# A change to a kernel

A Trainium2 kernel in raw Bass. Each change is traced through the code before it is run; then its result is given, and at the end why.

## The inputs

From the reference program:

~~~python
kernel_name = 'mk_flamingo_gated_d1_seqx_r2_1c6727'
~~~

The reference program's inputs, by name, type and shape:

~~~text
x: float32 [4, 1024, 512]
ctx_1024: float32 [4, 64, 512]
g_xattn: float32 [1]
g_ffn: float32 [1]
L0_xattn_w_q: float32 [512, 1024]
L0_xattn_w_k: float32 [512, 1024]
L0_xattn_w_v: float32 [512, 1024]
L0_xattn_w_o: float32 [1024, 512]
L0_ffn_w_gate: float32 [1536, 512]
L0_ffn_w_up: float32 [1536, 512]
L0_ffn_w_down: float32 [512, 1536]
~~~

## The kernel

This version passes the check below. Parts that the changes do not touch are left out, as marked.

~~~python
from contextlib import ExitStack
import concourse.bass as bass
from concourse import mybir
F32 = mybir.dt.float32
F32R = mybir.dt.float32r
I16 = mybir.dt.int16
U16 = mybir.dt.uint16
ALU = mybir.AluOpType
ACT = mybir.ActivationFunctionType
X = mybir.AxisListType.X
RMAX = bass.bass_isa.ReduceOp.max
P = 128
B, S, H = 4, 1024, 512
CK = 64
HEADS, HD = 16, 64
INNER = HEADS * HD
I = 1536
TOK = B * S
KT = H // P
PAIRS = HEADS // 2
IT = I // P
QT = TOK // P
BQ = S // P
FT = TOK // 512
BLK = 32
NBLK = 512 // BLK
LN_EPS = 1e-5
TINY = 1e-12
QMAX = 32767.0
SIG_ONE = 65536.0
SCALE = HD ** -0.5
LEAD = {}
def at(sem, base, n):
    assert n + LEAD[sem.name] >= 1, (sem.name, n)
    return sem, base + (n + LEAD[sem.name])
def head_starts(pool, sems):
    for s in sems:
        if LEAD[s.name]:
            pool.sem_inc(s, LEAD[s.name])
def flamingo_block(nc, x, ctx, g_xattn, g_ffn, w_q, w_k, w_v, w_o, w_gate, w_up, w_down, out):
# ... lines 41 to 43 left out
    wsc = [[nc.dram_tensor(f"w{n}_{part}", (P, IT * 512), F32).ap() for part in ("hi", "lo")]
           for n in ("gate", "up", "down")]
    x1_d = nc.dram_tensor("x1_d", (TOK, H), F32).ap()
    xn_d = nc.dram_tensor("xn_d", (TOK, H), F32).ap()
    x_d = [nc.dram_tensor(f"xs{part}_d", (FT, P, KT * 512), F32).ap() for part in ("h", "l")]
    gate_d = nc.dram_tensor("gate_d", (QT, P, IT * P), F32).ap()
    up_d = nc.dram_tensor("up_d", (QT, P, IT * P), F32).ap()
# ... lines 51 to 53 left out
    with ExitStack() as top:
        phase_sems = []
        def sb(scope, name, shape, dt):
            return scope.enter_context(nc.sbuf_tensor(name, shape, dt))
        def pb(scope, name, n=512):
            return scope.enter_context(nc.psum_tensor(name, [P, n], F32))
        def sem(name, lead=0):
            s = nc.alloc_semaphore(name=name)
            LEAD[s.name] = lead
            phase_sems.append(s)
            return s
        def lasting(name):
            s = nc.alloc_semaphore(name=name)
            LEAD[s.name] = 0
            return s
        def release_sems():
            nc.clear_and_free_semaphores(phase_sems)
            nc.all_engine_barrier()
            phase_sems.clear()
# ... lines 73 to 88 left out
        with ExitStack() as ff:
            W = [sb(ff, f"W{part}", [P, IT, 512], F32R) for part in ("h", "l")]
            w_in = [[sem(f"w_{n}_in{c}") for c in range(4)] for n in ("gate", "up", "down")]
            x_pair = [[sb(ff, f"xp{part}{n}", [P, KT, 512], F32R) for part in ("h", "l")] for n in range(2)]
            first_u = [sem(f"x_u_in{n}") for n in range(2)]
            load_w = [lambda eng, c, d=d, s=s: load_weights(eng, W, d, s, c) for d, s in zip(wsc, w_in)]
# ... lines 95 to 100 left out
ROUNDS = 4
def load_weights(eng, W, d, w_in, c):
    for part, src in zip(W, d):
        eng.dma_start(part[:, 3 * c:3 * c + 3, :].bitcast(F32),
                      src.rearrange("p (i k) -> p i k", k=512)[:, 3 * c:3 * c + 3, :]).then_inc(w_in[c], 16)
class Jobs:
    def __init__(self, mk, ph, tag, R, NJ, bank):
        nc, sb, pb, sem, _ = mk
        self.R, self.NJ = R, NJ
# ... lines 110 to 117 left out
        self.bank = bank
# ... lines 119 to 124 left out
def blocks(ap):
    return ap.rearrange("p (b k) -> p b k", k=BLK)
def spread(ap):
    return ap.unsqueeze(2).to_broadcast([P, NBLK, BLK])
def job_load(sp, J, i, q, src):
    sp.wait_ge(*at(J.deq_done, J.R * i, q - J.NJ + 1))
    sp.sem_inc(J.apart, 1)
    sp.dma_start(J.w[q % J.NJ][:, :], src).then_inc(J.loaded[q % J.NJ], 16)
def job_scale(dve, J, i, q):
    n = q % J.NJ
    dve.wait_ge(*at(J.loaded[n], 16 * (J.R // J.NJ) * i, 16 * (q // J.NJ + 1)))
    dve.tensor_reduce(J.mx[:, n, :], blocks(J.w[n][:, :]), X, ALU.max, apply_absolute_value=True).then_inc(J.max_done, 1)
    dve.wait_ge(*at(J.max_done, J.R * i, q + 1))
    dve.tensor_scalar(J.s[:, n, :], J.mx[:, n, :], 1.0 / 7.0, TINY, ALU.mult, ALU.max).then_inc(J.scale_done, 1)
    dve.wait_ge(*at(J.scale_done, J.R * i, q + 1))
    dve.reciprocal(J.inv[:, n, :], J.s[:, n, :]).then_inc(J.inv_done, 1)
def job_divide(pool, J, i, q):
    n = q % J.NJ
    pool.wait_ge(*at(J.inv_done, J.R * i, q + 1))
    pool.tensor_tensor(blocks(J.w[n][:, :]), blocks(J.w[n][:, :]), spread(J.inv[:, n, :]), ALU.mult).then_inc(J.div_done, 1)
def job_integer(dve, J, i, q):
    n = q % J.NJ
    dve.wait_ge(*at(J.div_done, J.R * i, q + 1))
    dve.tensor_scalar(J.q[n][:, :], J.w[n][:, :], 1.0, None, ALU.mult).then_inc(J.int_done, 1)
    dve.wait_ge(*at(J.int_done, J.R * i, q + 1))
    dve.wait_ge(*at(J.turned, J.R * i, q - J.NJ + 1))
    dve.tensor_tensor(blocks(J.d[n][:, :]), blocks(J.q[n][:, :]), spread(J.s[:, n, :]), ALU.mult).then_inc(J.deq_done, 1)
def job_turn(pe, J, i, q, ident):
    n, m = q % J.NJ, q % len(J.bank)
    pe.wait_ge(*at(J.lo_done, J.R * i, q - len(J.bank) + 1))
    pe.wait_ge(*at(J.deq_done, J.R * i, q + 1))
    for kt in range(4):
        mm = pe.transpose(J.bank[m][:, kt * P:(kt + 1) * P], J.d[n][:, kt * P:(kt + 1) * P], ident[:, :])
    mm.then_inc(J.turned, 1)
def job_hi(act, J, i, q):
    n, m = q % J.NJ, q % len(J.bank)
    act.wait_ge(*at(J.stored[n], 32 * (J.R // J.NJ) * i, 32 * (q // J.NJ)))
    act.wait_ge(*at(J.turned, J.R * i, q + 1))
    act.activation(J.hi[n][:, :], J.bank[m][:, :], ACT.Copy).then_inc(J.hi_done, 1)
def job_lo(dve, J, i, q):
    n, m = q % J.NJ, q % len(J.bank)
    dve.wait_ge(*at(J.stored[n], 32 * (J.R // J.NJ) * i, 32 * (q // J.NJ)))
    dve.wait_ge(*at(J.hi_done, J.R * i, q + 1))
    dve.tensor_tensor(J.lo[n][:, :], J.bank[m][:, :], J.hi[n][:, :].bitcast(F32), ALU.subtract).then_inc(J.lo_done, 1)
def job_store(sp, J, i, q, dsts):
    n = q % J.NJ
    sp.wait_ge(*at(J.lo_done, J.R * i, q + 1))
    for part, dst in zip((J.hi[n], J.lo[n]), dsts):
        src = part[:, :].bitcast(F32)
        if len(dst.shape) == 3:
            src = src.rearrange("p (i h) -> p i h", h=P)
        sp.dma_start(dst, src).then_inc(J.stored[n], 16)
def by_input(w, r, c):
    return [d[:, bass.ds(r * (3 * 512) + c * 512, 512)] for d in w]
def diagonal(act, t, bd, b, done):
    for a in range(2):
        rows = slice(a * 64, a * 64 + 64)
        act.activation(bd[rows, :, a * 64:a * 64 + 64], t[rows, :, bass.ds(CK * b, CK)], ACT.Copy).then_inc(done, 1)
def front_phase(mk, xf, cf, weights, g_xattn, g_ffn, w_src, w_dst, x1_d, xn_d, ident, mask, half, xmx, cols):
# ... lines 184 to 186 left out
    with ExitStack() as ph:
# ... lines 188 to 198 left out
        pTh = sb(ph, "pTh", [P, INNER], F32R)
# ... lines 200 to 212 left out
        pT = pb(ph, "pT", 1024)
        pX = pb(ph, "pX")
        pO = pb(ph, "pO")
        JB = 4
        J = Jobs(mk, ph, "pj", JB, 2, [pX])
        with ExitStack() as early:
            wk = sb(early, "wk", [P, KT, INNER], F32)
            wv = sb(early, "wv", [P, KT, INNER], F32)
            wq = sb(early, "wq", [P, KT, INNER], F32)
            cx = sb(early, "cx", [P, 2, H], F32)
            cT = sb(early, "cT", [P, KT, B * CK], F32)
        Ah = sb(ph, "Ah", [P, KT, INNER], F32R)
        Al = sb(ph, "Al", [P, KT, INNER], F32R)
# ... lines 226 to 234 left out
        (stats_done, mean_done, eps_done, rstd_done, xn_done, xT_ps, xh_done, xl_done,
         s_ps, max_done, sub_done, exp_done, sum_done, rec_done, prob_done,
         o_ps, x1_done, stats2_done, mean2_done, eps2_done, rstd2_done, x2_done, x2max_done) = (sem(n, 8) for n in
            """stats mean eps rstd xn xT_ps xh xl s_ps max sub exp sum rec prob
               o_ps x1 stats2 mean2 eps2 rstd2 x2 x2max""".split())
        pT_ps, pTh_done, pTl_done = (sem(n, 16) for n in ("pT_ps", "pTh", "pTl"))
        kbd_set, vbd_set = sem("kbd_set"), sem("vbd_set")
        apart_p = sem("apart_p")
        masked, apart, sx_red, sx_spread, sx_scale = (sem(n) for n in ("masked", "apart", "sx_red", "sx_spread", "sx_scale"))
        ch_ps, ch_hi, ch_lo = sem("ch_ps"), sem("ch_hi"), sem("ch_lo", 2)
# ... lines 245 to 247 left out
        NCH = 16
        HC = INNER // 2
        def schedule(eng, step):
            for k in range(-2, 3):
                step(0, k, lambda j: j >= 0, False)
            with eng.Fori(0, B - 1) as b:
                for k in range(3, BQ + 3):
                    step(b, k, lambda j: True, True)
            for k in range(3, BQ + 3):
                step(B - 1, k, lambda j: j < BQ, False)
        def matrices(k, have):
            if k in (0, 1):
                return k, 0
            if k in (BQ, BQ + 1) and have(k):
                return k - BQ, 1
            return None, 0
        def job_at(k, jobs, delay):
            q = k - 3 - delay
            return q if jobs and 0 <= q < JB else None
        def job_src(b, q):
            q, b = q % JB, b + q // JB
            return w_src[q][bass.ds(b % 3, 1), :, :].rearrange("a p k -> (a p) k")
        def job_dst(b, q):
            return [d[:, bass.ds(q * (3 * 512) + b * 512, 512)] for d in w_dst]
        halves = [slice(h * 512, h * 512 + 512) for h in range(2)]
        def part(s, b, j, h):
            return at(s, 2 * BQ * b, 2 * j + h + 1)
        def tile(s, b, j):
            return at(s, BQ * b, j + 1)
        @block.sync
        def _(sp):
            def load(w, d, s, r):
                sp.dma_start(w[:, :, r * HC:(r + 1) * HC],
                             d.rearrange("(t p) n -> p t n", p=P)[:, :, r * HC:(r + 1) * HC]).then_inc(s[r], 16)
            def load_x(j):
                sp.dma_start(xin[j][:, :], xf[j * P:(j + 1) * P, :]).then_inc(x_in[j], 16)
# ... lines 284 to 298 left out
            def step(b, k, have, jobs):
# ... lines 300 to 308 left out
                q = job_at(k, jobs, 2)
                if q is not None:
                    job_store(sp, J, b, q, job_dst(b, q))
                q = job_at(k, jobs, 1)
                if q is not None:
                    job_load(sp, J, b, q + J.NJ, job_src(b, q + J.NJ))
            schedule(sp, step)
# ... lines 316 to 321 left out
        def _(pool):
# ... lines 323 to 334 left out
            def rstd(b, j, mv_, rs_, mean_s, eps_s, rstd_s, used):
                n = j % 2
                pool.wait_ge(*tile(mean_s, b, j))
                pool.wait_ge(*tile(used, b, j - 2))
                pool.tensor_tensor(rs_[:, n, 0:1], mv_[:, n, 1:2], half[:, 1:2], ALU.add).then_inc(eps_s, 1)
                pool.wait_ge(*at(eps_s, 2 * BQ * b, 2 * j + 1))
                pool.tensor_tensor(rs_[:, n, 1:2], rs_[:, n, 0:1], half[:, 0:1], ALU.pow).then_inc(eps_s, 1)
                pool.wait_ge(*at(eps_s, 2 * BQ * b, 2 * j + 2))
                pool.sem_inc(apart_p, 1)
                pool.tensor_scalar(rs_[:, n, 2:3], mv_[:, n, 0:1], rs_[:, n, 1:2], -1.0, ALU.mult, ALU.mult).then_inc(rstd_s, 1)
            def step(b, k, have, jobs):
# ... lines 346 to 355 left out
                q = job_at(k, jobs, 0)
                if q is not None:
                    job_divide(pool, J, b, q)
            schedule(pool, step)
        @block.scalar
        def _(act):
            act.dma_start(RAW_X, g_xattn.unsqueeze(0).to_broadcast([P, 1])).then_inc(g_in, 16)
            act.dma_start(RAW_F, g_ffn.unsqueeze(0).to_broadcast([P, 1])).then_inc(g_in, 16)
            def normal(b, j, to, src, mv_, rs_, done):
                n = j % 2
                act.activation(to[n][:, :], src[:, :], ACT.Identity, bias=rs_[:, n, 2:3], scale=rs_[:, n, 1:2]).then_inc(done, 1)
            def step(b, k, have, jobs):
                which, ahead = matrices(k, have)
                if k == 5 and have(BQ):
                    diagonal(act, kT, kbd, b + 1, kbd_set)
                    diagonal(act, vT, vbd, b + 1, vbd_set)
                if have(k - 2):
                    j = k - 2
                    act.wait_ge(*tile(o_ps, b, j - 1))
                    for h, cs in enumerate(halves):
                        act.wait_ge(*part(pT_ps, b, j, h))
                        act.activation(pTh[:, cs], pT[:, cs], ACT.Copy).then_inc(pTh_done, 1)
                q = job_at(k, jobs, 2)
                if q is not None:
                    job_hi(act, J, b, q)
                def exponentials():
                    if have(k - 1):
                        j = k - 1
                        act.wait_ge(*tile(sub_done, b, j))
                        act.activation(pr[j % 2][:, :], pr[j % 2][:, :], ACT.Exp).then_inc(exp_done, 1)
                def high():
                    if have(k + 1):
                        j = k + 1
                        act.wait_ge(*tile(xT_ps, b, j))
                        act.wait_ge(*tile(s_ps, b, j - 2))
                        act.activation(xh[j % 2][:, :], pX[:, :], ACT.Copy).then_inc(xh_done, 1)
                def normals():
                    if have(k - 3):
                        j = k - 3
                        act.wait_ge(*tile(rstd2_done, b, j))
                        act.wait_ge(*at(x2_out[j % 2], 8 * BQ * b, 16 * (j // 2)))
                        act.wait_ge(*tile(x2max_done, b, j - 2))
                        normal(b, j, x2, x1[j % 2], mv2, rs2, x2_done)
                    if have(k + 2) and k + 2 >= 2:
                        j = k + 2
                        act.wait_ge(*tile(rstd_done, b, j))
                        act.wait_ge(*tile(xT_ps, b, j - 2))
                        normal(b, j, xn, xin[j % BQ], mv, rs, xn_done)
                if which != 0:
                    exponentials()
                    high()
                for n in range(8) if which is not None else ():
                    if which == 0 and n == 2:
                        exponentials()
                    act.wait_ge(*at(ch_ps, NCH * b, NCH * ahead + 8 * which + n + 1))
                    if which == 0:
                        act.activation(Ah[:, n // 2, (n % 2) * 512:(n % 2 + 1) * 512], pT[:, (n % 2) * 512:(n % 2 + 1) * 512],
                                       ACT.Copy, scale=SCALE).then_inc(ch_hi, 1)
                    else:
                        act.activation(Vh[:, n, :], pT[:, (n % 2) * 512:(n % 2 + 1) * 512], ACT.Copy).then_inc(ch_hi, 1)
                if which == 0:
                    high()
                normals()
            def copied(dst, src, ready, count, done):
                act.wait_ge(ready, count)
                act.activation(dst.rearrange("p a b -> p (a b)"), src, ACT.Copy).then_inc(done, 1)
# ... lines 422 to 443 left out
        def _(dve):
            def chunk_low(b, ahead, which, n):
                dve.wait_ge(*at(ch_hi, NCH * b, NCH * ahead + 8 * which + n + 1))
                bank = pT[:, (n % 2) * 512:(n % 2 + 1) * 512]
                if which == 0:
                    cs = slice((n % 2) * 512, (n % 2 + 1) * 512)
                    dve.scalar_tensor_tensor(out=Al[:, n // 2, cs], in0=bank, scalar=SCALE, in1=Ah[:, n // 2, cs].bitcast(F32),
                                             op0=ALU.mult, op1=ALU.subtract).then_inc(ch_lo, 1)
                else:
                    dve.tensor_tensor(Vl[:, n, :], bank, Vh[:, n, :].bitcast(F32), ALU.subtract).then_inc(ch_lo, 1)
            def scores_down(b, j):
                n = j % 2
                s3 = pS[n][:, :].rearrange("p (h c) -> p h c", c=CK)
                p3 = pr[n][:, :].rearrange("p (h c) -> p h c", c=CK)
                dve.wait_ge(*tile(s_ps, b, j))
                dve.wait_ge(*part(pT_ps, b, j - 2, 1))
                src = s3
                if j % BQ == 0:
                    dve.tensor_tensor(p3, s3, mask[:, :].unsqueeze(1).to_broadcast([P, HEADS, CK]), ALU.add).then_inc(masked, 1)
                    dve.wait_ge(masked, b + (j // BQ + 1))
                    src = p3
                dve.tensor_reduce(smx[:, n, :], src, X, ALU.max).then_inc(max_done, 1)
                dve.wait_ge(*tile(max_done, b, j))
                dve.tensor_tensor(p3, src, smx[:, n, :].unsqueeze(2).to_broadcast([P, HEADS, CK]), ALU.subtract).then_inc(sub_done, 1)
            def statistics(b, j):
                n = j % 2
                dve.wait_ge(*at(x_in[j % BQ], 16 * b, 16 * (j // BQ + 1)))
                dve.wait_ge(*tile(mean_done, b, j - 2))
                dve.bn_stats(st[:, n, :], xin[j % BQ][:, :]).then_inc(stats_done, 1)
                dve.wait_ge(*tile(stats_done, b, j))
                dve.wait_ge(*tile(xn_done, b, j - 2))
                dve.sem_inc(apart, 1)
                dve.bn_aggr(mv[:, n, :], st[:, n, :]).then_inc(mean_done, 1)
            def residual(b, j):
                n = j % 2
                dve.wait_ge(*tile(o_ps, b, j))
                dve.wait_ge(*at(x1_out[n], 8 * BQ * b, 16 * (j // 2)))
                dve.wait_ge(*tile(x2_done, b, j - 2))
                dve.scalar_tensor_tensor(out=x1[n][:, :], in0=pO[:, :], scalar=TG_X, in1=xin[j % BQ][:, :],
                                         op0=ALU.mult, op1=ALU.add).then_inc(x1_done, 1)
                dve.wait_ge(*tile(x1_done, b, j))
                dve.bn_stats(st2[:, n, :], x1[n][:, :]).then_inc(stats2_done, 1)
                dve.wait_ge(*tile(stats2_done, b, j))
                dve.sem_inc(apart, 1)
                dve.bn_aggr(mv2[:, n, :], st2[:, n, :]).then_inc(mean2_done, 1)
            def sums(b, j):
                n = j % 2
                dve.wait_ge(*tile(exp_done, b, j))
                dve.tensor_reduce(ssum[:, n, :], pr[n][:, :].rearrange("p (h c) -> p h c", c=CK), X, ALU.add).then_inc(sum_done, 1)
                dve.wait_ge(*tile(sum_done, b, j))
                dve.wait_ge(*tile(prob_done, b, j - 2))
                dve.reciprocal(srec[:, n, :], ssum[:, n, :]).then_inc(rec_done, 1)
            def largest(b, j):
                dve.wait_ge(*tile(x2_done, b, j))
                dve.tensor_reduce(xmx[:, bass.ds(BQ * b + j, 1)], x2[j % 2][:, :], X, ALU.max,
                                  apply_absolute_value=True).then_inc(x2max_done, 1)
            def step(b, k, have, jobs):
                which, ahead = matrices(k, have)
                chunks = [lambda n=n: chunk_low(b, ahead, which, n) for n in range(8)] if which is not None else []
                def some(n):
                    for _ in range(min(n, len(chunks))):
                        chunks.pop(0)()
                if have(k - 2):
                    j = k - 2
                    for h, cs in enumerate(halves):
                        dve.wait_ge(*part(pTh_done, b, j, h))
                        dve.tensor_tensor(pTl[:, cs], pT[:, cs], pTh[:, cs].bitcast(F32), ALU.subtract).then_inc(pTl_done, 1)
                q = job_at(k, jobs, 2)
                if q is not None:
                    job_lo(dve, J, b, q)
                early = which is not None or not have(BQ)
                if early and have(k - 3):
                    residual(b, k - 3)
                if have(k - 1):
                    scores_down(b, k - 1)
                if not early and have(k - 3):
                    residual(b, k - 3)
                q = job_at(k, jobs, 1)
                if q is not None:
                    job_integer(dve, J, b, q)
                if which == 0:
                    some(2)
                if have(k + 2) and k + 2 >= 2:
                    statistics(b, k + 2)
                some(2 if which == 0 else 1)
                q = job_at(k, jobs, 0)
                if q is not None:
                    job_scale(dve, J, b, q)
                if have(k - 1):
                    sums(b, k - 1)
                some(2 if which == 0 else 3)
                if which == 0:
                    some(8)
                if have(k + 1):
                    j = k + 1
                    dve.wait_ge(*tile(xh_done, b, j))
                    dve.wait_ge(*tile(s_ps, b, j - 2))
                    dve.tensor_tensor(xl[j % 2][:, :], pX[:, :], xh[j % 2][:, :].bitcast(F32), ALU.subtract).then_inc(xl_done, 1)
                some(2)
                if have(k - 3):
                    largest(b, k - 3)
                some(8)
            for j in range(2):
                statistics(0, j)
            schedule(dve, step)
            dve.wait_ge(*at(x2max_done, 0, QT))
            dve.tensor_reduce(T0, xmx[:, :], X, ALU.max).then_inc(sx_red, 1)
            dve.wait_ge(sx_spread, 1)
            dve.tensor_reduce(T1, pX[:, 0:P], X, ALU.max).then_inc(sx_scale, 1)
            dve.wait_ge(sx_scale, 1)
            dve.tensor_scalar(S_X, T1, 1.0 / QMAX, TINY, ALU.mult, ALU.max).then_inc(sx_scale, 1)
            dve.wait_ge(sx_scale, 2)
            dve.reciprocal(INV_X, S_X).then_inc(sx_scale, 1)
            dve.wait_ge(sx_scale, 3)
        @block.tensor
        def _(pe):
            def chunk(b, ahead, which, n):
                pe.wait_ge(*at(ch_lo, NCH * b, NCH * ahead + 8 * which + n - 1))
                bank = pT[:, (n % 2) * 512:(n % 2 + 1) * 512]
                if which == 0:
                    if n == 0:
                        pe.wait_ge(kbd_set, 2 * b + 2 * ahead + 2)
                    for q in range(4):
                        pair = (n % 2) * 4 + q
                        mm = pe.matmul(bank[:, q * P:(q + 1) * P], wqT[:, pair, (n // 2) * P:(n // 2 + 1) * P],
                                       kbd[:, pair, :], start=True, stop=True)
                else:
                    if n == 0:
                        pe.wait_ge(vbd_set, 2 * b + 2 * ahead + 2)
                        pe.wait_ge(wo_in, 16)
                    mm = pe.matmul(bank, vbd[:, n, :], wo[:, n, :], start=True, stop=True)
                mm.then_inc(ch_ps, 1)
            def values(b, k, have):
                which, ahead = matrices(k, have)
                j = k - 2
                if have(j):
                    pe.wait_ge(*tile(x1_done, b, j - 1))
                for p in range(PAIRS):
                    cs = slice(p * P, (p + 1) * P)
                    if have(j):
                        if p % 4 == 0:
                            pe.wait_ge(*part(pTl_done, b, j, p // 4))
                        for ps_, vs in ((pTh, Vh), (pTh, Vl), (pTl, Vh)):
                            mm = pe.matmul(pO[:, :], ps_[:, cs], vs[:, p, :],
                                           start=(p == 0 and ps_ is pTh and vs is Vh),
                                           stop=(p == PAIRS - 1 and ps_ is pTl))
                        if p == PAIRS - 1:
                            mm.then_inc(o_ps, 1)
                    if which is not None:
                        chunk(b, ahead, which, p)
            def scores(b, k):
                pe.wait_ge(*tile(xl_done, b, k))
                pe.wait_ge(*tile(sub_done, b, k - 2))
                for kt in range(KT):
                    cs = slice(kt * P, (kt + 1) * P)
                    if k % BQ == 0:
                        pe.wait_ge(*at(ch_lo, NCH * b, NCH * (k // BQ) + 2 * kt + 2))
                    for xs, As in ((xh, Ah), (xh, Al), (xl, Ah)):
                        for hf in range(2):
                            mm = pe.matmul(pS[k % 2][:, hf * 512:(hf + 1) * 512], xs[k % 2][:, cs],
                                           As[:, kt, hf * 512:(hf + 1) * 512],
                                           start=(kt == 0 and xs is xh and As is Ah),
                                           stop=(kt == KT - 1 and xs is xl))
                mm.then_inc(s_ps, 1)
            def step(b, k, have, jobs):
                which, ahead = matrices(k, have)
                if have(k - 2):
                    j = k - 2
                    pe.wait_ge(*tile(prob_done, b, j))
                    pe.wait_ge(*part(pTl_done, b, j - 1, 1))
                    for p in range(PAIRS):
                        if k % BQ == 2 and p % 4 == 0:
                            pe.wait_ge(*at(ch_lo, NCH * b, NCH * (k // BQ) + NCH - 1 + p // 4))
                        mm = pe.transpose(pT[:, p * P:(p + 1) * P], pr[j % 2][:, p * P:(p + 1) * P], ident[:, :])
                        if p % 4 == 3:
                            mm.then_inc(pT_ps, 1)
                def turn_x():
                    if have(k + 1):
                        j = k + 1
                        pe.wait_ge(*tile(xn_done, b, j))
                        pe.wait_ge(*tile(xl_done, b, j - 1))
                        q = job_at(k, jobs, 2)
                        if q is not None:
                            pe.wait_ge(*at(J.lo_done, JB * b, q + 1))
                        for kt in range(KT):
                            mm = pe.transpose(pX[:, kt * P:(kt + 1) * P], xn[j % 2][:, kt * P:(kt + 1) * P], ident[:, :])
                        mm.then_inc(xT_ps, 1)
                if which != 0:
                    if have(k) and k >= 0:
                        scores(b, k)
                    turn_x()
                values(b, k, have)
                if which == 0:
                    turn_x()
                    scores(b, k)
                q = job_at(k, jobs, 1)
                if q is not None:
                    pe.wait_ge(*tile(xl_done, b, k + 1))
                    job_turn(pe, J, b, q, ident)
            pe.wait_ge(id_set, 1)
            pe.wait_ge(ctx_in, 16)
            for kt in range(KT):
                for t in range(2):
                    mm = pe.transpose(pw[kt // 2][:, (kt % 2) * 256 + t * P:(kt % 2) * 256 + (t + 1) * P],
                                      cx[:, t, kt * P:(kt + 1) * P], ident[:, :])
# ... lines 649 to 651 left out
            def project(w, r, s_in, ready, s_ps):
                pe.wait_ge(s_in[r // 2], 16)
                for s, n in ready:
                    pe.wait_ge(s, n)
                for a in range(2):
                    for kt in range(KT):
                        mm = pe.matmul((pk, pv)[r % 2][:, a * 256:(a + 1) * 256], w[:, kt, (2 * r + a) * P:(2 * r + a + 1) * P],
                                       cT[:, kt, :], start=(kt == 0), stop=(kt == KT - 1))
                mm.then_inc(s_ps, 1)
# ... lines 661 to 675 left out
def gate_phase(mk, xn_d, x_d, x_pair, gate_d, wsc, w_src, W, w_in, load_w, ident, S_X, INV_X, GPOS, GNEG):
    nc, sb, pb, sem, sems = mk
    with ExitStack() as ph:
        Wh, Wl = W
        xh, xl = ([pair[part] for pair in x_pair] for part in range(2))
        xr = [sb(ph, f"xr{n}", [P, 4, H], F32) for n in range(2)]
        xq = [sb(ph, f"gxq{n}", [P, KT, 512], I16) for n in range(2)]
        gmx = sb(ph, "gmx", [P, 2, FT * IT], F32)
        NS = 4
        stage = [sb(ph, f"gst{n}", [P, 512], F32) for n in range(NS)]
        JR = 6
        NJ = 3
        J = Jobs(mk, ph, "gj", JR, NJ, [pb(ph, "gjbank")])
# ... lines 689 to 698 left out
        def job_src(i, q):
            r = i + q // JR
            q = q % JR
            if isinstance(r, int):
                return w_src[1 + q // 3][r, q % 3, :, :]
            return w_src[1 + q // 3][bass.ds(r, 1), q % 3, :, :].rearrange("a p k -> (a p) k")
        def job_dst(i, q):
            if q < 3:
                return by_input(wsc[1], i, q)
            return [d.rearrange("p (i h) -> p i h", h=H)[:, 4 * (q - 3):4 * (q - 3) + 4, bass.ds(i * P, P)] for d in wsc[2]]
        def rows(T):
            return xn_d[bass.ds(T * 512, 512), :].rearrange("(q p) d -> p q d", p=P)
        def traffic(sp, i, last=False):
            for t in range(2):
                if not last:
                    sp.wait_ge(*at(xl_done, 2 * KT * i, KT * t + KT))
                    for part, dst in zip((xh[t], xl[t]), x_d):
                        sp.dma_start(dst[bass.ds(2 * i + t, 1), :, :].rearrange("a p k -> (a p) k"),
                                     part[:, :, :].bitcast(F32).rearrange("p k n -> p (k n)")).then_inc(x_out[t], 16)
                for it in range(IT):
                    m = IT * t + it
# ... lines 720 to 722 left out
                    sp.dma_start(dst.rearrange("a p k -> (a p) k"), stage[n][:, :]).then_inc(st_out[n], 16)
                    if last and t == 1 and it in (2, 5, 8):
                        c = it // 3
                        for n in range(NJ):
                            sp.wait_ge(*at(J.stored[n], 0, 32 * (2 * c + 1)))
                        load_w[1](sp, c)
                    if it == 6 and not last:
                        src = rows((2 * i + (t + 3)) % FT)
                        sp.wait_ge(*at(xT_ps, 2 * KT * i, KT * t + 2 * KT))
                        sp.dma_start(xr[(t + 1) % 2][:, :, :], src).then_inc(xr_in[(t + 1) % 2], 16)
                    if it in (2, 6, 10) and not (last and 3 * t + it // 4 + 2 >= JR):
                        q = 3 * t + it // 4
                        job_load(sp, J, i, q + 2, job_src(i, q + 2))
# ... lines 736 to 762 left out
        def _(act):
            def parts(i, T):
                n = T % 2
                for kt in range(KT):
                    act.wait_ge(*at(xT_ps, 2 * KT * i, KT * T + kt + 1))
                    if T:
                        act.wait_ge(*at(xl_done, 2 * KT * i, KT * (T - 2) + kt + 1))
                    act.activation(xq[n][:, kt, :], pX[kt][:, :], ACT.Copy, scale=INV_X).then_inc(xq_done, 1)
            def high(i, T, kt):
                act.wait_ge(*at(xq_done, 2 * KT * i, KT * T + kt + 1))
                act.wait_ge(*at(x_out[T % 2], 32 * i, 32 * (T // 2)))
                act.activation(xh[T % 2][:, kt, :], xq[T % 2][:, kt, :], ACT.Copy).then_inc(xh_done, 1)
# ... lines 775 to 777 left out
            def evictions(i, last=False):
                for t in range(2):
                    for it in range(IT):
# ... lines 781 to 785 left out
                        act.activation(stage[n][:, :], pG[m % 3][:, :], ACT.Copy, scale=S_X).then_inc(g_sb, 1)
                        if it == 4 and not (last and t):
                            parts(i, t + 1)
                        if it in range(5, 5 + KT) and not (last and t):
                            high(i, t + 1, it - 5)
                        if it in (3, 7, 11):
# ... lines 792 to 796 left out
        def _(dve):
            def low(i, T, kt):
                n = T % 2
                dve.wait_ge(*at(xh_done, 2 * KT * i, KT * T + kt + 1))
                dve.tensor_tensor(xl[n][:, kt, :], xq[n][:, kt, :], xh[n][:, kt, :].bitcast(F32), ALU.subtract).then_inc(xl_done, 1)
            for kt in range(KT):
                low(0, 0, kt)
            def extremes(i, last=False):
                for t in range(2):
                    for it in range(IT):
# ... lines 807 to 809 left out
                        dve.tensor_reduce(gmx[:, 0, bass.ds(2 * IT * i + m, 1)], stage[m % NS][:, :], X, ALU.max).then_inc(g_pos, 1)
                        if it in range(6, 6 + KT) and not (last and t):
                            low(i, t + 1, it - 6)
                        q = 3 * t + it // 4
# ... lines 814 to 828 left out
        def _(pool):
            head_starts(pool, sems)
            with pool.Fori(0, FT // 2) as i:
                for q in range(JR):
                    job_divide(pool, J, i, q)
        @block.tensor
        def _(pe):
            def transposes(i, T):
                n = T % 2
                pe.wait_ge(*at(xr_in[n], 16 * i, 16 * (T // 2 + 1)))
                for kt in range(KT):
                    if T:
                        pe.wait_ge(*at(xq_done, 2 * KT * i, KT * (T - 1) + kt + 1))
                    for q in range(4):
                        mm = pe.transpose(pX[kt][:, q * P:(q + 1) * P], xr[n][:, q, kt * P:(kt + 1) * P], ident[:, :])
                    mm.then_inc(xT_ps, 1)
            def gates(i, last=False):
                for t in range(2):
                    for it in range(IT):
# ... lines 848 to 853 left out
                        else:
                            ready = None
                        product(pe, pG[m % 3], Wh, Wl, xh[t], xl[t], it, ready).then_inc(g_ps, 1)
                        if it == 3 and not (last and t):
                            transposes(i, t + 1)
                        if it % 4 == 3:
# ... lines 860 to 864 left out
def product(pe, ps, Wh, Wl, xh, xl, it, ready):
    for kt in range(KT):
        if ready:
            ready(kt)
        for Ws, xs in ((Wh, xh), (Wh, xl), (Wl, xh)):
            mm = pe.matmul(ps[:, :], Ws[:, it, kt * P:(kt + 1) * P], xs[:, kt, :],
                           start=(kt == 0 and Ws is Wh and xs is xh), stop=(kt == KT - 1 and Ws is Wl))
    return mm
def everywhere(pe, ps, column, ident):
    return pe.transpose(ps, column.to_broadcast([P, P]), ident[:, :])
def up_phase(mk, x_d, x_pair, first_u, gate_d, up_d, W, w_in, load_w, ident, nq, umx, fmx, sci, scu, S_X, cols, tmp):
    nc, sb, pb, sem, sems = mk
    GPOS, GNEG, A2, AMAX, S_G, INV_G, S_F2, C_F, S_U, INV_U = cols
    GMAX = A2[:, 0:1]
    T0, T1, T2, T3, T4 = tmp
    with ExitStack() as ph:
        Wh, Wl = W
        NS = 3
        stage = [sb(ph, f"ust{n}", [P, 512], F32) for n in range(NS)]
        NG, NM = 3, 2
        gb = [sb(ph, f"gb{n}", [P, I], F32) for n in range(NG)]
        mb = [sb(ph, f"mb{n}", [P, I], U16) for n in range(NM)]
        NU = 6
        pU = [pb(ph, f"pU{n}") for n in range(NU)]
        pR = pb(ph, "upR")
        ORDER = [FT - 2, FT - 1, *range(FT - 2)]
        HT = FT // 2
# ... lines 892 to 899 left out
        SPREAD_AT = IT * HT + 5
        TAIL = FT * IT - SPREAD_AT - 2
        def slot_of(k):
            return k * IT * HT // QT if k < QT else SPREAD_AT + 1 + (k - QT) * TAIL // QT
        slot = {(m // IT, m % IT): [k for k in range(2 * QT) if slot_of(k) == m] for m in range(FT * IT)}
        def m_by_pool(k):
            return k >= QT and k % 4 == 3
        due = {(m // IT, m % IT): [k for k in range(2 * QT) if slot_of(k) == m - 1 - m_by_pool(k)] for m in range(FT * IT)}
        def freed(eng, k):
            by = m_by_pool(k)
            eng.wait_ge(pm_done if by else m_done, len([q for q in range(k + 1) if m_by_pool(q) == by]))
        @block.sync
        def _(sp):
# ... lines 913 to 915 left out
            for j, T in enumerate(ORDER):
                for it in range(IT):
# ... lines 918 to 920 left out
                    sp.dma_start(up_d[4 * T + it // 3, :, (it % 3) * 512:(it % 3 + 1) * 512], stage[n][:, :]).then_inc(st_out[n], 16)
                    if it < KT and 1 <= j < FT - 1:
                        for part, src in zip(x_pair[(j + 1) % 2], x_d):
                            sp.dma_start(part[:, it, :].bitcast(F32),
                                         src[ORDER[j + 1], :, it * 512:(it + 1) * 512]).then_inc(xp_in[(j + 1) % 2], 16)
                    for k in due[j, it]:
                        if k + NG < QT:
                            freed(sp, k)
                            sp.dma_start(gb[k % NG][:, :], gate_d[k + NG, :, :]).then_inc(g_in[k % NG], 16)
                    if j == FT - 1 and it in (2, 5, 8):
                        load_w[2](sp, it // 3)
                    if j == FT - 1 and it in (0, 4):
                        part = it // 4
                        for n in range(NS):
                            sp.wait_ge(st_out[n], 16 * (IT // NS))
                        sp.dma_start(x_pair[0][part][:, :, :].bitcast(F32).rearrange("p k n -> p (k n)")[:, 0:I],
                                     up_d[4 * ORDER[0] + part, :, :]).then_inc(first_u[part], 16)
            for n in range(NS):
                sp.wait_ge(st_out[n], 16 * FT * IT // NS)
# ... lines 940 to 955 left out
            def sigmoid(k):
                if k >= QT:
                    freed(act, k - NG)
                else:
                    act.wait_ge(n_done, k + 1)
                act.activation(gb[k % NG][:, :], nq[:, k % QT, :], ACT.Sigmoid, scale=S_G).then_inc(sig_done, 1)
# ... lines 962 to 975 left out
        def _(dve):
            seq = [0]
            def link(ins):
                seq[0] += 1
                ins.then_inc(link_s, 1)
                dve.wait_ge(link_s, seq[0])
            def sigmoid_int(k):
                if m_by_pool(k):
                    return
                dve.wait_ge(sig_done, k + 1)
                if k >= NM:
                    dve.wait_ge(f_done, k - NM + 1)
                dve.tensor_scalar(mb[k % NM][:, :], gb[k % NG][:, :], SIG_ONE, None, ALU.mult).then_inc(m_done, 1)
            def lowest(k):
                freed(dve, k)
                dve.sem_inc(apart_v, 1)
                dve.tensor_tensor_reduce(out=mb[k % NM][:, :], in0=nq[:, k, :], in1=mb[k % NM][:, :],
                                         scale=-1.0, scalar=fmx[:, k % NG:k % NG + 1], op0=ALU.mult, op1=ALU.max,
                                         accum_out=fmx[:, k % NG:k % NG + 1]).then_inc(f_done, 1)
            def gated(k):
                freed(dve, k)
                dve.scalar_tensor_tensor(out=nq[:, k - QT, :], in0=nq[:, k - QT, :], scalar=C_F, in1=mb[k % NM][:, :],
                                         op0=ALU.mult, op1=ALU.mult).then_inc(f_done, 1)
            def scale_of_f():
# ... lines 1000 to 1005 left out
                link(dve.tensor_tensor(T2, T4, T1, ALU.max))
                link(dve.tensor_scalar(T3, S_G, 1.0 / SIG_ONE, None, ALU.mult))
                link(dve.tensor_tensor(T4, T2, T3, ALU.mult))
                link(dve.tensor_scalar(S_F2, T4, 1.0 / QMAX, TINY, ALU.mult, ALU.max))
# ... lines 1010 to 1017 left out
            dve.wait_ge(fmx_set, 1)
            dve.tensor_scalar(sci[:, 0:1], GMAX, INV_G, None, ALU.mult).then_inc(pos_n, 1)
            dve.wait_ge(pos_sig, 1)
            dve.tensor_scalar(scu[:, 0:1], T3, SIG_ONE, None, ALU.mult).then_inc(pos_m, 1)
            for j in range(FT):
                for it in range(IT):
# ... lines 1024 to 1046 left out
        def _(pe):
            def ups(i, t):
                if not isinstance(i, int) or i:
                    pe.wait_ge(*at(xp_in[t], 16 * 2 * KT * i, 0))
                for it in range(IT):
                    if it % 3 == 0:
                        pe.wait_ge(w_in[it // 3], 32)
                    m = IT * t + it
                    pe.wait_ge(*at(u_sb, 2 * IT * i, m - NU + 1))
                    product(pe, pU[m % NU], Wh, Wl, x_pair[t][0], x_pair[t][1], it, None).then_inc(u_ps, 1)
                    if isinstance(i, int) and IT * (2 * i + t) + it == SPREAD_AT:
                        pe.wait_ge(red, 1)
                        everywhere(pe, pR[:, 0:P], T0, ident).then_inc(spread_s, 1)
# ... lines 1060 to 1070 left out
def down_phase(mk, x_pair, first_u, up_d, x1_d, of, W, w_in, load_w, ident, nq, pmx, cols, tmp):
# ... lines 1072 to 1074 left out
    with ExitStack() as dn:
        Wh, Wl = W
        flat = [[part[:, :, :].rearrange("p k n -> p (k n)") for part in pair] for pair in x_pair]
        ub = [sb(dn, f"dub{n}", [P, I], F32) for n in range(2)]
        ui = [sb(dn, f"dui{n}", [P, I], I16) for n in range(2)]
        u_in = [sem(f"d_u_in{n}") for n in range(2)]
        ui_done = sem("d_ui")
        def load_up(sp, g):
            sp.dma_start(ub[g % 2][:, :], up_d[g, :, :]).then_inc(u_in[g % 2], 16)
        def integers(act, g):
            act.wait_ge(u_in[g % 2], 16 * (g // 2 + 1))
            act.activation(ui[g % 2][:, :], ub[g % 2][:, :], ACT.Copy, scale=INV_U).then_inc(ui_done, 1)
        with ExitStack() as ph:
            ORDER = [*range(QT - 8, QT), *range(QT - 8)]
            xub = [*(flat[n][part].bitcast(F32)[:, 0:I] for n in range(2) for part in range(2)), ub[0][:, :], ub[1][:, :]]
            xui = [ui[0], ui[1], *(sb(ph, f"xui{n}", [P, I], I16) for n in range(2, 4))]
            fa = [sb(ph, f"xfa{n}", [P, I], I16) for n in range(2)]
            NB, NI, NF = len(xub), len(xui), len(fa)
# ... lines 1093 to 1097 left out
            def by_act(k):
                return k % 8 in (0, 2, 3, 5, 6)
            @block.sync
            def _(sp):
                for k, g in enumerate(ORDER):
                    if k < 2:
                        continue
                    if k >= NB:
                        sp.wait_ge(xui_done, k - NB + 1)
                    sp.dma_start(xub[k % NB], up_d[g, :, :]).then_inc(xu_in[k % NB], 16)
                for g in range(2):
                    sp.wait_ge(xui_done, [k for k in range(QT) if k % NB == 4 + g][-1] + 1)
                    load_up(sp, g)
                load_w(sp, 3)
# ... lines 1112 to 1126 left out
            def _(dve):
                seq = [0]
                def link(ins):
                    seq[0] += 1
                    ins.then_inc(link_s, 1)
                    dve.wait_ge(link_s, seq[0])
                dve.memset(pmx[:, :], 0.0).then_inc(pmx_set, 1)
                dve.wait_ge(pmx_set, 1)
                def largest(out, f, u, scale, column, done):
                    dve.sem_inc(apart, 1)
                    dve.tensor_tensor_reduce(out=out, in0=f, in1=u, scale=scale, scalar=column, op0=ALU.mult, op1=ALU.max,
                                             accum_out=column).then_inc(done, 1)
                for k, g in enumerate(ORDER):
# ... lines 1140 to 1146 left out
                    else:
                        halves = len([q for q in range(k + 1) if not by_act(q)])
                        if halves >= 2:
                            dve.wait_ge(half_done, halves - 1)
# ... lines 1151 to 1153 left out
                dve.wait_ge(p_done, QT)
                dve.wait_ge(half_done, len([k for k in range(QT) if not by_act(k)]))
                dve.tensor_reduce(T0, pmx[:, 0:3], X, ALU.max).then_inc(red, 1)
                link(dve.tensor_tensor(T2, S_F2, S_U, ALU.mult))
# ... lines 1158 to 1165 left out
            def _(pe):
                pe.wait_ge(red, 1)
                everywhere(pe, pR[:, 0:P], T0, ident).then_inc(spread_s, 1)
        with ExitStack() as ph:
            oq = [sb(ph, f"doq{n}", [P, I], I16) for n in range(2)]
            oh, ol = ([flat[n][part][:, 0:I] for n in range(2)] for part in range(2))
            xr = [flat[n][0].bitcast(F32)[:, I:I + H] for n in range(2)]
            yo = [sb(ph, f"dyo{n}", [P, H], F32) for n in range(2)]
# ... lines 1174 to 1179 left out
            def consumed(g):
                return 7 * (g // 4) + (g % 4 + 1 if g % 4 < 3 else 7)
            def finished(g):
                return 7 * (g // 4) + 3 + g % 4 + 1
            @block.gpsimd
            def _(pool):
                head_starts(pool, [y_done])
            @block.sync
            def _(sp):
                def load_x(g):
                    if g >= 2:
                        sp.wait_ge(*at(y_done, 0, g - 1))
                    sp.dma_start(xr[g % 2], x1_d[g * P:(g + 1) * P, :]).then_inc(x_in[g % 2], 16)
                def output(g):
                    sp.wait_ge(*at(y_done, 0, g + 1))
                    sp.dma_start(of[g * P:(g + 1) * P, :], yo[g % 2][:, :]).then_inc(y_out[g % 2], 16)
# ... lines 1196 to 1209 left out
            def pieces(g):
                return [(a * 512, (a + 1) * 512) for a in range(3)] if g == 0 else [(0, I)]
            @block.scalar
            def _(act):
                def high(g):
                    if g >= 2:
                        act.wait_ge(d_ps, consumed(g - 2))
                    for a, (lo, hi) in enumerate(pieces(g)):
                        act.wait_ge(o_done, g + 3 if g else a + 1)
                        act.activation(oh[g % 2][:, lo:hi], oq[g % 2][:, lo:hi], ACT.Copy).then_inc(oh_done, 1)
# ... lines 1220 to 1227 left out
                def finish(g):
                    n = g % 2
                    dve.wait_ge(d_ps, finished(g))
                    dve.wait_ge(x_in[n], 16 * (g // 2 + 1))
                    if g >= 2:
                        dve.wait_ge(y_out[n], 16 * (g // 2))
                    dve.scalar_tensor_tensor(out=yo[n][:, :], in0=pD[4 * (g // 4 % 2) + g % 4][:, :], scalar=C_OUT, in1=xr[n],
                                             op0=ALU.mult, op1=ALU.add).then_inc(y_done, 1)
                def quantize(g):
                    n = g % 2
                    dve.wait_ge(ui_done, g + 1)
                    if g >= 2:
                        dve.wait_ge(ol_done, 3 * (g - 1))
                    for lo, hi in pieces(g):
                        dve.scalar_tensor_tensor(out=oq[n][:, lo:hi], in0=nq[:, g, lo:hi], scalar=C_O,
                                                 in1=ui[n][:, lo:hi], op0=ALU.mult, op1=ALU.mult).then_inc(o_done, 1)
                def low(g):
                    n = g % 2
                    for a, (lo, hi) in enumerate(pieces(g)):
                        dve.wait_ge(oh_done, g + 3 if g else a + 1)
                        dve.tensor_tensor(ol[n][:, lo:hi], oq[n][:, lo:hi], oh[n][:, lo:hi].bitcast(F32),
                                          ALU.subtract).then_inc(ol_done, 1 if g == 0 else 3)
# ... lines 1250 to 1260 left out
            def _(pe):
                def matmuls(t, c, a, qs):
                    n, it = c % 2, 3 * c + a
                    for q in qs:
                        cs = slice(a * 512 + q * P, a * 512 + (q + 1) * P)
                        for os_, Ws in ((oh, Wh), (oh, Wl), (ol, Wh)):
                            mm = pe.matmul(pD[4 * t + q][:, :], os_[n][:, cs], Ws[:, it, :],
                                           start=(it == 0 and os_ is oh and Ws is Wh),
                                           stop=(it == IT - 1 and os_ is ol))
                    return mm
                with pe.Fori(0, FT // 2) as i:
# ... lines 1272 to 1286 left out
_INS = ["x", "ctx_1024", "g_xattn", "g_ffn", "L0_xattn_w_q", "L0_xattn_w_k", "L0_xattn_w_v", "L0_xattn_w_o",
        "L0_ffn_w_gate", "L0_ffn_w_up", "L0_ffn_w_down"]
def kernel(**inputs):
# ... lines 1290 to 1295 left out
    for name in _INS:
        a = _np.ascontiguousarray(inputs[name])
        arrays[f"in_{name}"] = a
        args.append(nc.dram_tensor(f"in_{name}", a.shape, _mybir.dt.from_np(a.dtype), kind="ExternalInput").ap())
    out = nc.dram_tensor("out_0", (B, S, H), F32, kind="ExternalOutput").ap()
# ... lines 1301 to 1304 left out
~~~

## The check

Each version is built for the chip and then run in the instruction-level simulator with its race detector on. The run must end, and the outputs must be finite and agree with the reference within bounds. A version can fail by a data race, a semaphore race, a deadlock, NaN or inf, wrong values, a read of memory that it has not written, or a refusal by the build. The simulator fills memory that was never written with NaN and refuses most reads of bytes that still belong to an earlier tile.

## Change 1, to the kernel above

~~~diff
--- before.py
+++ after.py
@@ -503,6 +503,8 @@
                 def some(n):
                     for _ in range(min(n, len(chunks))):
                         chunks.pop(0)()
+                if which == 0 and have(k - 3):
+                    residual(b, k - 3)
                 if have(k - 2):
                     j = k - 2
                     for h, cs in enumerate(halves):
@@ -512,7 +514,7 @@
                 if q is not None:
                     job_lo(dve, J, b, q)
                 early = which is not None or not have(BQ)
-                if early and have(k - 3):
+                if early and which != 0 and have(k - 3):
                     residual(b, k - 3)
                 if have(k - 1):
                     scores_down(b, k - 1)
@@ -521,6 +523,8 @@
                 q = job_at(k, jobs, 1)
                 if q is not None:
                     job_integer(dve, J, b, q)
+                if which is None and have(k - 1):
+                    sums(b, k - 1)
                 if which == 0:
                     some(2)
                 if have(k + 2) and k + 2 >= 2:
@@ -529,7 +533,7 @@
                 q = job_at(k, jobs, 0)
                 if q is not None:
                     job_scale(dve, J, b, q)
-                if have(k - 1):
+                if which is not None and have(k - 1):
                     sums(b, k - 1)
                 some(2 if which == 0 else 3)
                 if which == 0:
@@ -539,10 +543,9 @@
                     dve.wait_ge(*tile(xh_done, b, j))
                     dve.wait_ge(*tile(s_ps, b, j - 2))
                     dve.tensor_tensor(xl[j % 2][:, :], pX[:, :], xh[j % 2][:, :].bitcast(F32), ALU.subtract).then_inc(xl_done, 1)
-                some(2)
+                some(8)
                 if have(k - 3):
                     largest(b, k - 3)
-                some(8)
             for j in range(2):
                 statistics(0, j)
             schedule(dve, step)
~~~

### Trace

1. The diff in order, all in `step` of the front phase's DVE stream.
 - Hunk 1: for `which == 0`, `residual(b, k-3)` moves ahead of the pTl subtractions and `job_lo`. It touches pO, x1, st2, mv2, `x1_done`, `stats2_done`, `mean2_done`.
 - Hunk 2: the old early site gains `which != 0`.
 - Hunk 3: for `which is None`, `sums(b, k-1)` moves ahead of `statistics` and `job_scale`. It touches pr, ssum, srec, `sum_done`, `rec_done`.
 - Hunk 4: the old sums site is kept for `which is not None`.
 - Hunk 5: `some(2)` becomes `some(8)` and the trailing `some(8)` goes, so `largest` follows every chunk. It touches pT, Vh, Vl, `ch_lo`, `x2max_done`.

2. Is each call made exactly once per step? `matrices` gives 0 at k=0 and at k=8 with have(8), 1 at k=1 and at k=9 with have(9), otherwise None.
 - At k=0, have(-3) is false, so no residual runs.
 - At k=8 in the loop the new site runs residual(5), and `which != 0` blocks the second one.
 - At k=9 `early` is true and which is 1, so the old site runs.
 - k=3..7 in the loop use the late site, since `early` is false.
 - In the last batch have(8) is false and which is None; k=3..10 take the early site, because None != 0.
 - The two sums conditions are complementary, and `x1_done` and `rec_done` advance in the same j order. No count changes.

3. Residual at k=8, j=5: can it wait on something that pTl(6) or job_lo(3) produces?
 - `tile(o_ps, b, 5)` is raised by `values` in PE step 7. That needs pTl_done for 5 (DVE step 7) and x1_done(4) (DVE step 7). PE step 7's `turn_x` asks for J.lo_done of q=2, from DVE step 7.
 - `tile(x2_done, b, 3)` comes from ACT `normals` in step 6.
 - `x1_out[1]` needs 32 for that batch, the stores of tiles 1 and 3. The store lines in `step` of sync are left out. x1(3) exists since DVE step 6, and the printed tail `job_store` of step 7 needs lo_done for q=2, already given.

 No edge leads back to DVE step 8.

4. In the other direction, pTl(6) waits for pTh(6). ACT first waits o_ps(5), then pT_ps(6), and PE's transposes need pTl_done(5). PE's `values(8)` needs x1_done(5), which now arrives earlier. The swap is consistent with both streams.

5. Memory for the moved residual.
 - pO is rewritten only after `pe.wait_ge(*tile(x1_done, b, j - 1))`.
 - x1[1] is guarded by x1_out and x2_done(3).
 - mv2[1] was read by pool's rstd before rstd2_done(3), hence before x2_done(3).
 - The bn_stats read of x1 keeps its x1_done wait, and bn_aggr keeps stats2_done. These waits travel inside the function.

6. Does early sums block on work that now follows it? Take k=5, j=4.
 - exp_done(4) is ACT step 5: pTh(3), job_hi(0), then `exponentials` at once because which is None. The diagonal calls print no wait.
 - sub_done(4) is from `scores_down` just above. job_hi(0) needs turned(0) from PE step 4, and PE's waits there include xl_done(5), from DVE step 4.
 - ACT step 4's `normals` needs statistics(6), also DVE step 4.

 Nothing here asks for statistics(7).

7. `prob_done` for j-2=2: pool's `step` is partly left out. pTl(3) at the start of DVE step 5 already implies prob_done(3), since PE waits `tile(prob_done, b, j)` before transposing. So that wait is already met. At k=10 in the last batch have(9) is false and no sums runs; k=8 there takes sums(7) with the same chain.

8. Could sums have relied on statistics' xn_done wait for ordering? Its pr read follows its own exp_done wait, srec is guarded by prob_done, and reciprocal by sum_done. The Trainium skill's VectorE page says a same-engine read-after-write needs a semaphore; both pairs keep one. bn_aggr still follows `dve.sem_inc(apart, 1)`.

9. Hunk 5 at k=9: four chunks before xl, then four before largest(6), formerly two. For which 0, `some(8)` had emptied the list before xl. Could chunk 6 or 7 need largest(6)?
 - ACT runs all eight high chunks before `normals`, and they wait only ch_ps.
 - PE's chunks sit in `values(9)`, needing x1_done(6) and both pTl_done(7) halves, all early in DVE step 9. Chunk 7 waits for low chunk 5.
 - x2max_done(6) is next wanted by x2(8) at step 11, that is k=3 of the next batch; x2_done(6) comes from ACT `normals` after the chunks.

 The dependency runs one way only.

10. Chunk data: PE writes a pT half after low chunk n-2, DVE subtracts after ch_hi, and PE reads pair p of Vh/Vl before issuing chunk p. Moving `largest` changes none of this, and x2[0] is protected from ACT's next write by `x2max_done, b, j - 2`.

11. No fault found. The riskiest new access is residual(5) ahead of pTl(6), closed by `wait_ge(*tile(o_ps, b, j))`, satisfied by PE step 7. The unprinted sync and pool steps leave a little doubt. The forecast is a pass.

Verdict before the run: it passes the check (chance of passing: 92 in 100).

### Result

The version failed with a data race.

~~~text
PsumBankConflict: PSUM bank conflict (core 0): PE WRITE(pT) and the earlier Activation READ(pT) both use PSUM bank 5, partitions 0-31, and nothing orders them: the earlier instruction is Activation instruction #94 and engine PE is only synchronized with Activation instructions through #93.
Prior Instruction I-1108 : ACT Activation wait:S[pT_ps]>=R[Activation_tmp_1105] out=[dt.float32r@pTh_set+512:[[1024, 128], [1, 512]]] in=[dt.float32@pT_set+512:[[1024, 128], [1, 512]], 0, 1, 0] func=ActivationFunctionType.Copy  update:S[pTh]++1
Current Instruction I-2962 :  PE Matmult wait:S[ch_lo]>=R[PE_tmp_2504] out=[dt.float32@pT_set+512:[[1024, 128], [1, 128]]] in=[dt.float32@kbd_set+512:[[1024, 128], [1, 128]], dt.float32@wqT_set+2048:[[4096, 128], [1, 128]]] start_tensor_calc=True stop_tensor_calc=True tile_size=(128, 128) tile_position=(0, 0) 
~~~

## Trying a fix

The PE write is `chunk` with n=1: offset `wqT_set+2048` is pair 4, q=0, `pT_set+512` the second half. The earlier Activation read, #94, is the h=1 copy into `pTh`. In step 8, `values` has waited at p=0 only for half 0 of tile 6's pTl. Chunk 1's `ch_lo` wait is 16+1-1 plus lead 2, that is 18, already supplied by the lead and the sixteen initial chunks. Formerly the wait for `x1_done` of tile 5 covered half 1, because DVE ran `residual(5)` after both pTl subtractions. Hunk 1 moved it ahead, so the half-1 wait at p=4 comes too late. A repair must order chunk 1 after half 1's pTl, which itself follows pTh. Waiting in `values` keeps residual early; k=9 gets the same protection.

~~~diff
--- before.py
+++ after.py
@@ -594,4 +594,6 @@
                             mm.then_inc(o_ps, 1)
                     if which is not None:
+                        if have(j) and p == 1:
+                            pe.wait_ge(*part(pTl_done, b, j, 1))
                         chunk(b, ahead, which, p)
             def scores(b, k):
~~~

DVE raises pTl half 1 only after `pTh_done` half 1, so the new wait orders chunk 1 after both readers of that half. Those subtractions need only transposes issued before `values` and the residual's earlier `o_ps`, so no cycle arises. The wait changes no count and repeats the target used at p=4. At k=0 and 1 `have(j)` is false. A further hidden dependence in the unprinted pool or sync lines is the remaining risk; a pass is likely. Chance of passing: 92 in 100.

The patched version passed the check.

The run confirms the wait together with all hunks, none tested alone; the patched version was not run on a chip. The race is cured and the early residual kept. At k=9 the wait repeats what `x1_done` of tile 6 already gives. "need only transposes issued before `values` and the residual's earlier `o_ps`" is false: `residual` also waits for `x1_out` and `x2_done`. The store that raises `x1_out` stands in left-out lines of sync, so that no cycle runs through it rests on the run. No other printed place needs mending.

## Why change 1 failed

The rule that decides the case is bank ordering: the Trainium skill's PSUM page says a TensorE write and another engine's access to one bank and quadrant at the same time raise an error and can return wrong data, so a chip is exposed too. Before the change, only DVE's program order, carried to PE by the residual's increment, protected the second half of pT from chunk 1 in step 8.

The trace in hindsight. Step 10 stopped short at "PE writes a pT half after low chunk n-2". The count is right, but for n=0 and 1 those low chunks belong to the previous matrices, so the wait says nothing about pTh(6) or pTl(6). Its "Moving `largest` changes none of this" holds for `largest`, but the moved residual was never tried against pT.

Step 4 saw that x1_done(5) "now arrives earlier" and closed with "The swap is consistent with both streams". It tested progress only. Step 5 checked pO, x1 and mv2 but not pT, which the same `x1_done` wait covered. Step 11 named the right move, residual(5) ahead of pTl(6), but called it closed by the o_ps wait, which guards the read of pO and not PE's later write of pT.

To carry over. When an instruction that raises a semaphore moves earlier in its engine's stream, or earlier work moves behind it, list every wait on that semaphore and check which accesses relied on the work that used to precede the increment, in buffers the moved instruction never touches as well.
